# A change to a kernel

A Trainium2 kernel in raw Bass for eight cores. Each change is traced through the code before it is run; then its result is given, and at the end why.

## The inputs

From the reference program:

~~~python
kernel_name = 'mk_conv_seq_d2_conv_nchw64_r2_8c1685'
~~~

The reference program's inputs, by name, type and shape, before any split over the cores:

~~~text
x: float32 [32, 32, 32, 32]
L0_conv_pe_g: float32 [32]
L0_conv_pe_b: float32 [32]
L0_conv_norm1_g: float32 [2, 32]
L0_conv_norm1_b: float32 [2, 32]
L0_conv_qkv_w: float32 [2, 32, 96]
L0_conv_qkv_b: float32 [2, 96]
L0_conv_proj_w: float32 [2, 32, 32]
L0_conv_proj_b: float32 [2, 32]
L0_conv_rpb: float32 [2, 225, 8]
L0_conv_norm2_g: float32 [2, 32]
L0_conv_norm2_b: float32 [2, 32]
L0_conv_fc1_w: float32 [2, 32, 64]
L0_conv_fc1_b: float32 [2, 64]
L0_conv_fc2_w: float32 [2, 64, 32]
L0_conv_fc2_b: float32 [2, 32]
L1_conv_Wg: float32 [16, 32]
L1_conv_bg: float32 [16]
L1_conv_Wz: float32 [32, 16]
L1_conv_bz: float32 [32]
~~~

## The kernel

This version passes the check below. Parts that the changes do not touch are left out, as marked.

~~~python
from contextlib import ExitStack
import numpy as np
import concourse.bass as bass
from concourse import mybir
F32 = mybir.dt.float32
F32R = mybir.dt.float32r
ACT = mybir.ActivationFunctionType
ALU = mybir.AluOpType
AX_X = mybir.AxisListType.X
P = 128
CORES = 8
C, SIDE = 32, 32
QUAD = P // C
IMGS = QUAD
TOK = SIDE * SIDE
WS, SHIFT, NH = 8, 4, 8
HD = C // NH
WTOK = WS * WS
SCALE = HD ** -0.5
HID = 2 * C
CI = C // 2
EPS = 1e-5
HALF = 512
HALVES = TOK // HALF
UNITS0 = (SIDE // WS) * (SIDE // (2 * WS))
GCOL = 32
EXP_AND_LN, GELU = 6, 10
def shape_constants():
# ... lines 29 to 36 left out
    spread = np.zeros((P, QUAD, QUAD, C), f)
    for t in range(QUAD):
        for i in range(QUAD):
            spread[C * t + i, t, i] = 1
    cols["spread"] = spread.reshape(P, QUAD * P)
    cols["eps"] = np.full((P, 1), EPS, f)
    cols["onehot"] = np.tile(np.eye(WTOK, dtype=f), (2, 2))
# ... lines 44 to 53 left out
    ind = np.zeros((P, 4, 2, WTOK), f)
# ... lines 55 to 61 left out
    cols["shift"] = (p[:, None] == (p - x + 16 + x % 16)[None]).astype(f)
    tok = np.arange(WTOK)
    ry, rx = tok // WS >= WS - SHIFT, tok % WS >= WS - SHIFT
    mask = np.zeros((P, 3, WTOK), f)
# ... lines 66 to 68 left out
    cols["mask"] = mask.reshape(P, 3 * WTOK)
    kind_of = 2 * ry + rx
    cls = np.zeros((P, 2, WTOK), f)
    off = np.zeros((P, 3, WTOK), f)
# ... lines 73 to 80 left out
    cols["off"] = off.reshape(P, 3 * WTOK)
# ... lines 82 to 85 left out
    cols["den"] = np.tile(p[:, None] % 32 == CI, (1, C)).astype(f)
# ... lines 87 to 93 left out
def window_pairs():
    y, x = np.divmod(np.arange(WTOK), WS)
    return (y[:, None] - y[None] + WS - 1) * (2 * WS - 1) + x[:, None] - x[None] + WS - 1
def lay_out(w):
# ... lines 98 to 101 left out
    for b in range(2):
        for name, key, at in (("n1g", "norm1_g", 0), ("n1b", "norm1_b", 0), ("n2g", "norm2_g", 0), ("n2b", "norm2_b", 0),
                              ("qb", "qkv_b", 0), ("kb", "qkv_b", C), ("vb", "qkv_b", 2 * C), ("pb", "proj_b", 0),
# ... lines 105 to 123 left out
    biases = np.stack([by_query, by_key], 1).reshape(2, 2, WTOK, NH * WTOK)
    return *beside(cols), biases
def build(nc, x, consts, spans, weights, places, biases, out):
    ctx = ExitStack()
    with ctx:
        def sb(name, shape, dt=F32, where=ctx):
            return where.enter_context(nc.sbuf_tensor(name, shape, dt))
        def sem(name):
            return ctx.enter_context(nc.semaphore(name))
        ps = ctx.enter_context(nc.psum_tensor("ps", [P, 8, HALF], F32))
# ... lines 134 to 136 left out
        def const(name):
            return cst[:, spans[name][0]:spans[name][1]]
        ident, centre = const("ident"), const("centre")
        img4, head8 = const("img4"), const("head8")
        mask = const("mask").rearrange("p (t m) -> p t m", t=3)
# ... lines 142 to 144 left out
        byq = sb("byq", [P, 2, NH * WTOK])
        byk = sb("byk", [P, 2, NH * WTOK])
        bmq = sb("bmq", [P, 4, NH, WTOK], F32R)
        bst = sb("bst", [P, 2, NH * WTOK], F32R)
        sc1 = sb("sc1", [P, 2, 3 * C])
        sc2 = sb("sc2", [P, 2, HID])
        wq = sb("wq", [P, 2, QUAD, C])
        wk = sb("wk", [P, 2, QUAD, C])
        wv = sb("wv", [P, 2, QUAD, C])
        wp = sb("wp", [P, 2, 2, C])
        w1 = sb("w1", [P, 2, 2, QUAD, C])
        w2 = sb("w2", [P, 2, 2, QUAD, C])
        folds = sb("folds", [P, 2, 6])
        def fold(blk, c):
            return folds[:, blk, c:c + 1]
        wg1 = sb("wg1", [P, GCOL])
        wghi = sb("wghi", [P, GCOL], F32R)
        wglo = sb("wglo", [P, GCOL], F32R)
        wgt = sb("wgt", [P, GCOL])
        wgu = sb("wgu", [P, GCOL])
        gw = sb("gw", [P, GCOL], F32R)
        gv = sb("gv", [P, 2, 8, GCOL])
        xq = sb("xq", [P, 2 * IMGS, P])
        hi4 = sb("hi4", [P, TOK], F32R)
        lo4 = sb("lo4", [P, TOK], F32R)
        lop = sb("lop", [P, QUAD, TOK], F32R)
        rop = sb("rop", [P, QUAD, TOK], F32R)
        m16 = sb("m16", [P, 2, 8, 2])
        m8 = sb("m8", [P, 2, 4])
        cr = sb("cr", [4, 2, P], F32R)
        ys = sb("ys", [P, 2, HALF])
        nd2 = sb("nd2", [P, 2, 2 * P])
        rcp = sb("rcp", [P, 2, P])
        tmp = sb("tmp", [P, 2, P])
        res = sb("res", [P, 2, P // SIDE, SIDE])
        sq = sb("sq", [P, HALVES, HALF])
        sd = sb("sd", [P, HALVES, P])
        rs = sb("rs", [P, HALVES, P])
        ge = sb("ge", [P, 2, 2, HALF])
        qm = sb("qm", [P, 2, 4, 2, WTOK], F32R)
        kbx = sb("kbx", [P, 2, 4, NH, WTOK], F32R)
        qx = sb("qx", [P, 2, 2, NH, WTOK])
        keyhot = sb("keyhot", [P, P], F32R)
        cls = sb("cls", [P, P], F32R)
        off = sb("off", [P, 3, WTOK], F32R)
# ... lines 190 to 196 stand in the diff
        mneg = sb("mneg", [P, 2, 32])
        mrow = sb("mrow", [P, 2, 32])
# ... lines 199 to 204 stand in the diff
        s_x = [sem(f"s_x{h}") for h in range(HALVES)]
        s_wts, s_rest, s_bm, s_biask = (
            sem("s_wts"), sem("s_rest"), sem("s_bm"), [sem(f"s_biask{b}") for b in range(2)])
        p_set, p_mask, s_onehot, s_ind, s_gw, s_bq0, s_bk0 = [sem(n) for n in (
            "p_set", "p_mask", "s_onehot", "s_ind", "s_gw", "s_bq0", "s_bk0")]
        s_byk, s_byhi, s_bst = sem("s_byk"), sem("s_byhi"), sem("s_bst")
        s_foldmm, s_fold, s_set = sem("s_foldmm"), sem("s_fold"), sem("s_set")
        s_wset = sem("s_wset")
        (s_cen, s_kept, s_sq, s_var, s_sd, s_rstd, s_bc, s_norm, s_aff, s_f1, s_gelu, s_f2, s_mres) = [
# ... lines 214 to 221 stand in the diff
        n_ops = [sem(f"n_ops{i}") for i in range(QUAD)]
        n_c = [sem(f"n_c{u}") for u in range(HALVES * IMGS)]
        n_first = [sem(f"n_first{n}") for n in range(2)]
        n_xq = [sem(f"n_xq{u}") for u in range(HALVES * IMGS)]
        n_out = [sem(f"n_out{n}") for n in range(2)]
        def after(eng, signal, count):
            if count > 0:
                eng.wait_ge(signal, count)
        def units(n, body):
            for i in range(n):
                body(i // 2, i % 2, lambda off: 0 <= i + off < n)
        varsel = const("varsel")
        spread = const("spread").rearrange("p (t n) -> p t n", t=QUAD)
        def half_cols(t, h):
            return t[:, h * HALF:(h + 1) * HALF]
        def turned(h):
            first = h * HALF + SHIFT * SIDE
            count = min(HALF, TOK - first)
            return [(first, count, 0)] + [(0, HALF - count, count)] * (count < HALF)
        def token_half(n, h):
            return turned(h) if n == 4 else [(h * HALF, HALF, 0)]
        def norm_banks(n, h):
            if h == 0 and n in (2, 4):
                return 2, 2, 2
            if (n, h) == (3, 0):
                return 1, 7, 4
            if (n, h) == (3, 1):
                return 6, 6, 6
            return 2 * h, 2 * h + 1, 4 + h
        def pcen(n, h):
            return ps[:, norm_banks(n, h)[0], :]
        def pvar(n, h):
            return ps[:, norm_banks(n, h)[1], 0:P]
        def pbc(n, h):
            return ps[:, norm_banks(n, h)[2], :]
        def centred(pe, n, h, src):
            for first, count, to in token_half(n, h):
                mm = nc.tensor.matmul(pcen(n, h)[:, to:to + count], centre, src[:, first:first + count], start=True, stop=True)
            mm.then_inc(s_cen[h], 1)
        def variances(pe, n, h):
            pe.wait_ge(s_sq[h], n + 1)
            for t in range(QUAD):
                mm = nc.tensor.matmul(pvar(n, h)[C * t:C * t + C], varsel, sq[:, h, t * P:(t + 1) * P],
                                      start=True, stop=True)
            mm.then_inc(s_var[h], 1)
        def factors(pe, n, h):
            pe.wait_ge(s_rstd[h], n + 1)
            for t in range(QUAD):
                mm = nc.tensor.matmul(pbc(n, h)[:, t * P:(t + 1) * P], spread[:, t], rs[:, h], start=True, stop=True)
            mm.then_inc(s_bc[h], 1)
        def keep_clock(bank, n):
            for _ in range(n):
                nc.tensor.matmul(ps[:, bank, 0:P], centre, centre, start=True, stop=True)
# ... lines 275 to 277 left out
        def deviations(act, n, h):
            act.wait_ge(s_var[h], n + 1)
            nc.scalar.activation(sd[:, h], pvar(n, h), ACT.Ln, bias=const("eps")).then_inc(s_sd[h], 1)
            act.wait_ge(s_sd[h], n + 1)
            nc.scalar.activation(rs[:, h], sd[:, h], ACT.Exp, scale=-0.5).then_inc(s_rstd[h], 1)
        def kept(act, n, h, dst):
            act.wait_ge(s_cen[h], n + 1)
            nc.scalar.activation(half_cols(dst, h), pcen(n, h), ACT.Copy).then_inc(s_kept[h], 1)
# ... lines 286 to 294 left out
            nc.scalar.add_instruction(mybir.InstLoadActFuncSet(name=nc.get_next_instruction_name(), act_func_set_id=number))
        def hidden(h, f):
            return ps[:, 2 + f if h else 3 - f, :]
        def expand(pe, blk, h):
            pe.wait_ge(s_norm[h], 2 * blk + 3)
            for f in range(2):
                nc.tensor.matmul(hidden(h, f), w1[:, blk, f].rearrange("p a b -> p (a b)"),
                                 half_cols(hn, h), start=True, stop=True).then_inc(s_f1[h], 1)
        def gelu(act, blk, h, f):
            act.wait_ge(s_f1[h], 2 * blk + f + 1)
            nc.scalar.activation(ge[:, h, f, :], hidden(h, f), ACT.Gelu,
                                 bias=fold(blk, 4 + f)).then_inc(s_gelu[h], 1)
        def contract(pe, blk, h):
            pe.wait_ge(s_gelu[h], 2 * blk + 2)
            for f in range(2):
                mm = nc.tensor.matmul(ps[:, 4 + h, :], w2[:, blk, f].rearrange("p a b -> p (a b)"), ge[:, h, f, :],
                                      start=(f == 0), stop=(f == 1))
            mm.then_inc(s_f2[h], 1)
        def mlp_residual(dve, blk, h):
            dve.wait_ge(s_f2[h], blk + 1)
            bank = ps[:, 4 + h, :]
            if blk == 1:
                for first, count, to in turned(h):
                    own = xb[:, first:first + count]
                    op = nc.vector.scalar_tensor_tensor(own, bank[:, to:to + count], v("f2b1"), own, ALU.add, ALU.add)
                op.then_inc(s_mres[h], 1)
                return
            bank, from_rows, to_rows = [t.rearrange("p (y x) -> p y x", x=SIDE) for t in (bank, half_cols(xa, h), half_cols(xb, h))]
            for x0, x1, tx in ((SHIFT, SIDE, 0), (0, SHIFT, SIDE - SHIFT)):
                op = nc.vector.scalar_tensor_tensor(to_rows[:, :, tx:tx + x1 - x0], bank[:, :, x0:x1], v("f2b0"),
                                                    from_rows[:, :, x0:x1], ALU.add, ALU.add)
            op.then_inc(s_mres[h], 1)
        def strip(blk, it):
            if blk == 0:
                return [(0, WS, WS * it)]
            if it < SIDE // WS - 1:
                return [(0, WS, WS * it + SHIFT)]
            return [(0, SHIFT, SIDE - SHIFT), (SHIFT, SHIFT, 0)]
        pq = ps[:, 0, 0:P].rearrange("p (w n) -> p w n", w=2)
        pvv = ps[:, 0, P:2 * P].rearrange("p (i g e d) -> p i g e d", i=IMGS, e=2, d=HD)
        pk = ps[:, 0, 2 * P:3 * P].rearrange("p (w n) -> p w n", w=2)
        EXP_BANKS = (1, 4, 5, 7)
# ... lines 337 to 346 stand in the diff
        def masked_kind(u):
            if u < UNITS0:
                return None
            it, k = divmod(u % UNITS0, 2)
            return (1, 2)[k] if it == SIDE // WS - 1 else (None, 0)[k]
        def bias_query_loads(u):
            return 16 * ((0, 0) if u < UNITS0 else (2, 4) if u < 2 * UNITS0 - 2 else (4, 8))[u % 2]
        def pairs(tile, b, a):
            return tile[:, b].rearrange("p (w a) x n -> p w a x n", a=2)[:, :, a]
        def half_of(blk, u):
            return (u % UNITS0 // 2) // 2 if blk == 0 else min(u % UNITS0 // 2, 1)
        def att_tensor(pe, u0, n, mlp, ahead, src):
            blk = u0 // n
            end = u0 + n
            def values(u, b, keyed):
# ... lines 362 to 376 stand in the diff
                if at == 0:
                    pe.wait_ge(a_qm, u + 1)
                    pe.wait_ge(a_kb, 2 * u + 1)
                    after(pe, s_biask[b], bias_query_loads(u))
                if at == 2:
                    pe.wait_ge(a_kb, 2 * u + 2)
                    if u == u0:
                        pe.wait_ge(a_kbd, blk + 1)
                after(pe, a_red, 4 * u + at - 1)
                nc.tensor.matmul(ps[:, 2 + at % 2, :], qm[:, b, t].rearrange("p j n -> p (j n)"),
                                 kbx[:, b, t].rearrange("p h m -> p (h m)"), start=True, stop=True).then_inc(a_mx, 1)
            def exp_scores(u, b):
                pe.wait_ge(a_k32, u + 1)
                pe.wait_ge(a_qx, u + 1)
                after(pe, a_exp, 4 * u)
                for w in range(2):
                    for i in range(IMGS):
                        r = slice(C * i, C * i + C)
                        nc.tensor.matmul(ps[WTOK * w:WTOK * w + WTOK, EXP_BANKS[i], :], k32[r, b, w],
                                         qx[r, b, w].rearrange("p h n -> p (h n)"), start=True, stop=False)
                kind = masked_kind(u)
                for i in range(IMGS):
                    o = ps[:, EXP_BANKS[i], :]
                    nc.tensor.matmul(o, keyhot[:], bst[:, blk], start=False, stop=False)
                    if kind is not None:
                        nc.tensor.matmul(o, cls[:], off[:, kind].unsqueeze(1).broadcast_to([P, NH, WTOK]),
                                         start=False, stop=False)
                    if i == 0:
                        pe.wait_ge(a_mxx, u + 1)
                    nc.tensor.matmul(o, ind[:, i], mxx[:, b].rearrange("p h n -> p (h n)"),
                                     start=False, stop=True).then_inc(a_s, 1)
            def sums(u, b):
# ... lines 409 to 433 stand in the diff
                                              start=True, stop=True)
                mm.then_inc(a_pr, 1)
            values(u0, 0, u0)
            queries_keys(u0, 0)
            ahead(0)
            pe.wait_ge(a_vx, u0 + 1)
            queries_keys(u0 + 1, 1)
            if blk == 0:
                keep_clock(7, 4)
            for at in range(2):
                if blk == 1:
                    pe.wait_ge(s_gelu[1], at + 1)
                max_scores(u0, 0, at)
            ahead(1)
            max_scores(u0, 0, 2)
            max_scores(u0, 0, 3)
            if blk == 0:
                keep_clock(7, 4)
            ahead(2)
            ahead(3)
            if blk == 1:
                pe.wait_ge(s_mres[1], 1)
            for u in range(u0, end):
                b = u % 2
                if u == end - 1:
                    pe.wait_ge(a_red, 4 * end)
                    pe.wait_ge(a_res, u0 + n // 2)
                    centred(pe, mlp, 0, src)
                exp_scores(u, b)
                if u == u0:
                    ahead(4)
                if u + 1 < end:
                    max_scores(u + 1, 1 - b, 0)
                    max_scores(u + 1, 1 - b, 1)
                else:
                    pe.wait_ge(s_kept[0], mlp + 1)
                    variances(pe, mlp, 0)
                if u + 2 < end:
                    queries_keys(u + 2, b)
                if u + 1 < end:
                    max_scores(u + 1, 1 - b, 2)
                if u > u0:
                    denominators(u - 1, 1 - b)
                if u + 1 < end:
                    values(u + 1, 1 - b, min(u + 3, end))
                    max_scores(u + 1, 1 - b, 3)
# ... lines 480 to 487 stand in the diff
            keep_clock(5, 5)
            contract(pe, blk, 0)
            keep_clock(5, 6)
            project(end - 1, 1, end)
        def att_scalar(act, u0, n, mlp, ahead):
            blk = u0 // n
            end = u0 + n
            def queries(u, b):
                act.wait_ge(a_qk, u + 1)
                after(act, a_qm, u - 1)
                after(act, a_qx, u - 1)
                nc.scalar.activation(q32[:, b], pq, ACT.Identity, bias=fold(blk, 0)).then_inc(a_q32, 1)
            def keys(u, b):
                after(act, a_s, 4 * u - 4)
                after(act, a_kb, 2 * u - 2)
                if u == u0 + 2:
                    act.wait_ge(a_kbd, blk + 1)
                nc.scalar.activation(k32[:, b], pk, ACT.Identity, bias=fold(blk, 1)).then_inc(a_k32, 1)
            def max_queries(u, b):
                act.wait_ge(a_q32, u + 1)
                after(act, a_mx, 4 * u - 4)
                for a in range(2):
                    for j in range(2):
                        r = slice(64 * a + C * j, 64 * a + C * j + C)
                        op = nc.scalar.activation(pairs(qm, b, a)[r, :, j], q32[r, b], ACT.Copy)
                op.then_inc(a_qm, 1)
            def exps(u, b, i):
                after(act, a_pv, u - 1)
                act.wait_ge(a_s, 4 * u + i + 1)
                nc.scalar.activation(ex[:, b, i, :], ps[:, EXP_BANKS[i], :], ACT.Exp).then_inc(a_exp, 1)
            def values(u, b):
                act.wait_ge(a_v, u + 1)
                after(act, a_pv, u - 1)
                for w in range(2):
                    r = slice(64 * w, 64 * w + 64)
                    for e in range(2):
                        at = 8 * e + HD * w
                        op = nc.scalar.activation(
                            vx[r, b].rearrange("p i (g e) c -> p i g e c", e=2)[:, :, :, e, at:at + HD],
                            pvv[r, :, :, e], ACT.Copy)
                op.then_inc(a_vx, 1)
# ... lines 529 to 535 stand in the diff
            max_queries(u0, 0)
            ahead(0)
            queries(u0 + 1, 1)
            keys(u0 + 1, 1)
            max_queries(u0 + 1, 1)
            ahead(1)
            ahead(2)
            for u in range(u0, end):
                b = u % 2
                if u == end - 1:
                    squares(act, mlp, 0)
                    kept(act, mlp, 0, hn)
                for i in range(IMGS):
                    exps(u, b, i)
# ... lines 550 to 555 stand in the diff
                    max_queries(u + 2, b)
# ... lines 557 to 562 stand in the diff
            table(EXP_AND_LN)
        def att_vector(dve, u0, n, tokens, mlp, ahead):
            rows = tokens[:].rearrange("p (y x) -> p y x", x=SIDE)
            blk = u0 // n
            end = u0 + n
            def spread(u, b):
                dve.wait_ge(a_q32, u + 1)
                after(dve, a_s, 4 * u - 4)
                nc.vector.tensor_tensor(
                    qx[:, b], q32[:, b].unsqueeze(2).broadcast_to([P, 2, NH, WTOK]),
                    head8.unsqueeze(1).unsqueeze(3).broadcast_to([P, 2, NH, WTOK]), ALU.mult).then_inc(a_qx, 1)
            def first_keys(u):
                dve.wait_ge(a_k32, u + 1)
                after(dve, a_mx, 4 * u)
                r = slice(64, P)
                nc.vector.tensor_tensor(
                    pairs(kbx, 0, 1)[r], k32[r, 0].unsqueeze(2).broadcast_to([64, 2, NH, WTOK]),
                    head8[r].unsqueeze(1).unsqueeze(3).broadcast_to([64, 2, NH, WTOK]), ALU.mult).then_inc(a_kbd, 1)
            def maxima(u, b, at):
                t = TILES[at]
                dve.wait_ge(a_mx, 4 * u + at + 1)
                nc.vector.tensor_reduce(mneg[:, b, NH * t:NH * t + NH],
                                        ps[:, 2 + at % 2, :].rearrange("p (h m) -> p h m", h=NH), AX_X, ALU.max,
                                        negate=True).then_inc(a_red, 1)
            def max_spread(u, b):
                dve.wait_ge(a_red, 4 * u + 4)
                nc.vector.transpose(mrow[:, b], mneg[:, b]).then_inc(a_mt, 1)
                dve.wait_ge(a_mt, u + 1)
                after(dve, a_s, 4 * u - 4)
                nc.vector.tensor_tensor(mxx[:, b].rearrange("p h (s n) -> p (h s) n", s=2),
# ... lines 593 to 604 stand in the diff
                for w in range(2):
                    window = ppr(u)[:, w, :].rearrange("p (r s) -> p r s", s=WS)
                    for r, count, y in strip(blk, it):
                        at = rows[:, y:y + count, 16 * b + 8 * w:16 * b + 8 * w + 8]
                        op = nc.vector.scalar_tensor_tensor(at, window[:, r:r + count], fold(blk, 3), at,
                                                            ALU.add, ALU.add)
                op.then_inc(a_res, 1)
            ahead(0)
            first_keys(u0)
            if blk == 0:
                spread(u0, 0)
            for at in range(4):
                maxima(u0, 0, at)
                if at == 1:
                    ahead(1)
            max_spread(u0, 0)
            if blk == 1:
                spread(u0, 0)
            ahead(2)
            for u in range(u0, end):
                b = u % 2
                if u - 3 >= u0:
# ... lines 627 to 643 stand in the diff
            nc.vector.tensor_tensor(ots[:, 1], nd[:, 1], rden[:, 1], ALU.mult).then_inc(a_ots, 1)
            residual(end - 2)
            mlp_residual(dve, blk, 0)
            residual(end - 1)
# ... lines 648 to 662 stand in the diff
                after(pool, a_mx, 4 * u - 4)
                pool.wait_ge(a_hs, staged)
                after(pool, a_ots, u - 3)
                for a in range(1 if u == u0 else 2):
                    r = slice(64 * a, 64 * a + 64)
                    nc.gpsimd.tensor_tensor(
                        pairs(kbx, b, a)[r], k32[r, b].unsqueeze(2).broadcast_to([64, 2, NH, WTOK]),
                        head8[r].unsqueeze(1).unsqueeze(3).broadcast_to([64, 2, NH, WTOK]), ALU.mult)\
                        .then_inc(a_kb, 2 if u == u0 else 1)
            def normalise(u, b, spreads):
                pool.wait_ge(a_kb, 2 * spreads)
# ... lines 674 to 697 stand in the diff
        set_steps, pool_steps = [0], [0]
        def settle(dve, op):
            set_steps[0] += 1
            op.then_inc(s_set, 1)
            dve.wait_ge(s_set, set_steps[0])
        def pool_settle(pool, op):
            pool_steps[0] += 1
            op.then_inc(p_set, 1)
            pool.wait_ge(p_set, pool_steps[0])
        def pfold(blk):
            return ps[:, 6 + blk, 0:64]
        def fold_product(blk, to, w, vector):
            for i in range(QUAD):
                mm = nc.tensor.matmul(pfold(blk)[C * i:C * i + C, to:to + 1], w, vector, start=True, stop=True)
            return mm
        def fold_tensor(blk):
            nc.tensor.matmul(pfold(blk)[:, 16:16 + C], const("sel")[0:C, :], v(f"rp{blk}")[0:C, :], start=True, stop=True)
            for c in range(3):
                fold_product(blk, c, v(f"rq{blk}")[0:C, c * C:(c + 1) * C], v(f"n1b{blk}")[0:C])
            for f in range(2):
                mm = fold_product(blk, 4 + f, v(f"r1{blk}")[0:C, f * C:(f + 1) * C], v(f"n2b{blk}")[0:C])
            mm.then_inc(s_foldmm, 1)
        def fold_values(pe, blk):
            pe.wait_ge(s_fold, blk + 1)
            fold_product(blk, 8, v(f"rp{blk}")[0:C, :], folds[0:C, blk, 2:3]).then_inc(s_foldmm, 1)
        def fold_vector(dve, blk):
            dve.wait_ge(s_foldmm, blk + 1)
            for j in range(2):
                nc.vector.tensor_scalar(wp[:, blk, j, :], pfold(blk)[:, 16:16 + C], const("jsel")[:, j:j + 1], None, ALU.mult)
            nc.vector.tensor_scalar(fold(blk, 0), pfold(blk)[:, 0:1], v(f"qb{blk}"), SCALE, ALU.add, ALU.mult)
            for c, name in ((1, "kb"), (2, "vb"), (4, "f1b0_"), (5, "f1b1_")):
                op = nc.vector.tensor_scalar(fold(blk, c), pfold(blk)[:, c:c + 1], v(f"{name}{blk}"), None, ALU.add)
            op.then_inc(s_fold, 1)
        def fold_last(dve, blk):
            dve.wait_ge(s_foldmm, blk + 3)
            nc.vector.tensor_scalar(fold(blk, 3), pfold(blk)[:, 8:9], v(f"pb{blk}"), None, ALU.add).then_inc(s_fold, 1)
        def weights_pool(pool, blk):
            nc.gpsimd.tensor_scalar(sc1[:, blk, 0:C], v(f"rq{blk}")[:, 0:C], v(f"n1g{blk}"), SCALE, ALU.mult, ALU.mult)
            nc.gpsimd.tensor_scalar(sc1[:, blk, C:3 * C], v(f"rq{blk}")[:, C:3 * C], v(f"n1g{blk}"), 0.0, ALU.mult, ALU.add)
            pool_settle(pool, nc.gpsimd.tensor_scalar(sc2[:, blk], v(f"r1{blk}"), v(f"n2g{blk}"), 0.0, ALU.mult, ALU.add))
            own = img4.unsqueeze(2).broadcast_to([P, QUAD, C])
            nc.gpsimd.tensor_tensor(wq[:, blk], sc1[:, blk, 0:C].unsqueeze(1).broadcast_to([P, QUAD, C]), own, ALU.mult)
            nc.gpsimd.tensor_tensor(wk[:, blk], sc1[:, blk, C:2 * C].unsqueeze(1).broadcast_to([P, QUAD, C]), own, ALU.mult)
            nc.gpsimd.tensor_tensor(wv[:, blk], sc1[:, blk, 2 * C:3 * C].unsqueeze(1).broadcast_to([P, QUAD, C]), own, ALU.mult)
# ... lines 742 to 747 left out
        def attention_zeros(pool):
            pool_settle(pool, nc.gpsimd.memset(vx[:].rearrange("p b t h e -> p (b t h e)"), 0.0))
            for j in range(2):
                for e in range(2):
                    at = 16 + 8 * e + HD * j
                    op = nc.gpsimd.memset(vx[64 * j:64 * j + 64].rearrange("p b t (g e) c -> p (b t) g e c", e=2)
                                          [:, :, :, e, at:at + HD], 1.0)
            return op
        def attention_onehots(dve):
            settle(dve, nc.vector.memset(qm[:].rearrange("p b t x n -> p (b t x n)").bitcast(F32), 0.0))
            dve.wait_ge(s_const, CONST_LOADED)
            nc.vector.tensor_copy(keyhot[:], const("onehot"))
            for a in range(2):
                other = slice(64 - 64 * a, 128 - 64 * a)
                one = const("onehot")[other].unsqueeze(1).broadcast_to([64, 4, 2 * WTOK])
                op = nc.vector.tensor_copy(
                    qm[other].rearrange("p b (w a) x n -> p (b w) a (x n)", a=2)[:, :, a], one)
            op.then_inc(s_onehot, 1)
        def bias_masked(kind):
# ... lines 767 to 769 left out
            return nc.gpsimd.tensor_tensor(
                to, plain, mask[:, kind].unsqueeze(1).broadcast_to([P, NH, WTOK]), ALU.add)
        def bias_high(act):
            act.wait_ge(s_byk, 64)
            nc.scalar.activation(bst[:], byk[:], ACT.Copy).then_inc(s_byhi, 1)
# ... lines 775 to 777 left out
        def bias_by_query(act):
            act.wait_ge(s_bq0, 32)
            for a in range(2):
                other = slice(64 - 64 * a, 128 - 64 * a)
                op = nc.scalar.activation(
                    kbx[other].rearrange("p b (w a) h m -> p (b w) a (h m)", a=2)[:, :, a],
                    byq[other, 0].unsqueeze(1).broadcast_to([64, 4, NH * WTOK]), ACT.Copy)
            op.then_inc(s_bk0, 1)
        def bias_rows(sp, b, ws, kind):
            for a in range(2):
                other = slice(64 - 64 * a, 128 - 64 * a)
                to = kbx[other].rearrange("p b (w a) h m -> p b a w (h m)", a=2)[:, b, a, ws]
                biases_of = bmq[other, kind].rearrange("p h m -> p (h m)").unsqueeze(1)\
                    .broadcast_to([64, ws.stop - ws.start, NH * WTOK])
                sp.dma_start(to.bitcast(F32), biases_of.bitcast(F32)).then_inc(s_biask[b], 16)
        def value_weights(pool):
            pool_settle(pool, nc.gpsimd.tensor_tensor(wg1[:], v("wg"), const("gone"), ALU.add))
            pool_settle(pool, nc.gpsimd.tensor_copy(wghi[:], wg1[:]))
            pool_settle(pool, nc.gpsimd.tensor_tensor(wglo[:], wg1[:], wghi[:].bitcast(F32), ALU.subtract))
            gp = const("gpart")
# ... lines 798 to 800 left out
        def split(dve, h):
            dve.wait_ge(s_mres[h], 2)
            for first, count, to in turned(h):
                at = h * HALF + to
                op = nc.vector.tensor_copy(hi4[:, at:at + count], xb[:, first:first + count])
            op.then_inc(n_hi, 1)
            dve.wait_ge(n_hi, h + 1)
            for first, count, to in turned(h):
                at = h * HALF + to
                op = nc.vector.tensor_tensor(lo4[:, at:at + count], xb[:, first:first + count],
                                             hi4[:, at:at + count].bitcast(F32), ALU.subtract)
            op.then_inc(n_lo, 1)
# ... lines 813 to 820 left out
        py = ps[:, 6, :]
        pnum, pden = ps[:, 7, 0:P], ps[:, 7, P:2 * P]
        pg = ps[:, 7, 2 * P:4 * P].rearrange("p (m c) -> p m c", m=BLOCKS)
        pm = ps[0:QUEUED, 7, 2 * P:3 * P]
# ... lines 825 to 828 left out
        def one_of(step, every, count):
            i, rest = divmod(step, every)
            return i if rest == 0 and 0 <= i < count else None
# ... lines 832 to 839 left out
        def nl_tensor(pe):
            def max_scores(m):
# ... lines 842 to 848 left out
                scores(ps[:, m % 3, :], lop[0:P - 1], rop[0:P - 1], i, *block_and_half(m)).then_inc(n_mx, 1)
# ... lines 850 to 859 left out
            def values(i):
                pe.wait_ge(n_cr, 2 * i + 1)
                for m in range(BLOCKS):
                    mm = nc.tensor.matmul(pg[:, m, :], lop[:, i, m * P:(m + 1) * P], gw[:], start=True, stop=True)
                mm.then_inc(n_g, 1)
            def exp_scores(e):
# ... lines 866 to 869 left out
                scores(ps[:, 3 + e % 3, :], lop, rop, u // 2, nb, u % 2).then_inc(n_s, 1)
            def sums(u, q):
# ... lines 872 to 875 left out
                for s in range(QUEUED):
                    nb = QUEUED * q + s
                    mm = nc.tensor.matmul(py[C * s:C * s + C, :], gv[:, u // 2 % 2, nb, :], e3[:, nb, :],
                                          start=(q == 0), stop=(q == 1))
                mm.then_inc(n_pv, 1)
            def finish(u):
# ... lines 882 to 886 left out
                for o, w in ((pnum, v("wz")), (pden, const("den"))):
                    for q in range(QUAD):
                        mm = nc.tensor.matmul(o[C * q:C * q + C, :], w, ys[:, u % 2, q * P:(q + 1) * P],
                                              start=True, stop=True)
                mm.then_inc(n_z, 1)
# ... lines 892 to 909 left out
        def add_tokens(engine, u):
            t = tmp[:, u % 2, :].rearrange("p (y x) -> p y x", x=SIDE)
            own = xq[:, u, :].rearrange("p (y x) -> p y x", x=SIDE)
            for x0, x1 in ((0, SIDE - SHIFT), (SIDE - SHIFT, SIDE)):
                tx = (x0 + SHIFT) % SIDE
                op = engine.tensor_tensor(res[:, u % 2, :, tx:tx + x1 - x0], t[:, :, x0:x1], own[:, :, x0:x1], ALU.add)
            return op
        def nl_vector(dve):
            def maxima(m):
# ... lines 919 to 921 left out
                nc.vector.tensor_reduce(m16[:, i % 2, nb, half:half + 1], ps[:, m % 3, :], AX_X,
# ... lines 923 to 930 left out
            def invert_sums(u, part):
                at = part * P // 2
                if part == 0:
                    dve.wait_ge(n_nd, u + 1)
                    after(dve, n_tmp, u - 1)
                nc.vector.reciprocal(rcp[:, u % 2, at:at + P // 2], nd2[:, u % 2, P + at:P + at + P // 2])\
                    .then_inc(n_rcp, 1)
            def finish_last(u):
                dve.wait_ge(n_z, u + 1)
                after(dve, n_tmp, u - 1)
                nc.vector.reciprocal(rcp[:, u % 2, :], pden).then_inc(n_rcp, 1)
# ... lines 942 to 948 left out
            def rest():
                split(dve, 1)
# ... lines 951 to 953 left out
                for step in range(AHEAD - 1, STEPS):
                    if step < SCORES:
                        maxima(step)
                    for part in range(2):
                        if (u := one_of(step - LEAD - FINISH_AT - 1 - 2 * part, BLOCKS, PARTS - 1)) is not None:
                            invert_sums(u, part)
                finish_last(PARTS - 1)
            return maxima, rest
        def nl_scalar(act):
            def shift_rows(u):
                act.wait_ge(n_mt, u + 1)
                nc.scalar.activation(cr[:, u % 2, :], pm, ACT.Copy).then_inc(n_cr, 1)
            def copy_values(i):
                act.wait_ge(n_g, i + 1)
                after(act, n_pv, 4 * (i - 1))
                nc.scalar.activation(gv[:, i % 2], pg, ACT.Copy).then_inc(n_gv, 1)
            def copy_sums(u):
                act.wait_ge(n_pv, 2 * u + 2)
                after(act, n_z, u - 1)
                nc.scalar.activation(ys[:, u % 2, :], py, ACT.Copy).then_inc(n_y, 1)
            def copy_result(u):
                act.wait_ge(n_z, u + 1)
                after(act, n_tmp, u - 1)
                nc.scalar.activation(nd2[:, u % 2, :], ps[:, 7, 0:2 * P], ACT.Copy).then_inc(n_nd, 1)
            act.wait_ge(n_hi, 2)
            for part in ((rop, 0, hi4), (rop, 1, hi4)), ((lop, 0, hi4),):
                first_operands(lambda out, at: nc.scalar.activation(out, at, ACT.Copy), 1, part, n_first[1])
            for step in range(STEPS):
                e = step - LEAD
                if 0 <= e < SCORES:
                    act.wait_ge(n_s, e + 1)
                    after(act, n_pv, e // QUEUED - 1)
                    nc.scalar.activation(e3[:, e % BLOCKS, :], ps[:, 3 + e % 3, :], ACT.Exp).then_inc(n_exp, 1)
# ... lines 987 to 1009 left out
        def nl_sync(sp):
# ... lines 1011 to 1025 left out
            def store(u):
                sp.wait_ge(n_res, u + 1)
                for q in range(QUAD):
                    y = image_rows(u, q)
                    sp.dma_start(out[u // 2, :, y:y + ROWS, :], res[C * q:C * q + C, u % 2]).then_inc(n_out[u % 2], 16)
# ... lines 1031 to 1078 left out
        def _(pool):
# ... lines 1080 to 1085 left out
            def between(u):
                if u == 0:
                    pool.wait_ge(s_bm, 32)
                pool.wait_ge(a_kb, 2 * min(u + 3, UNITS0))
# ... lines 1090 to 1093 left out
            pool.wait_ge(a_ots, UNITS0)
            value_weights(pool)
            pool.wait_ge(s_gw, 1)
            def rows_beside(u):
                tile, i = ((lop, 1.0), (rop, 0.0))[u % 2], u // 2
                if i < IMGS:
                    pool.wait_ge(a_kb, 2 * min(UNITS0 + u + 3, 2 * UNITS0))
                    pool.wait_ge(a_hs, min(UNITS0 + u + 4, 2 * UNITS0))
                    pool.wait_ge(a_ots, UNITS0 + max(u - 1, 0))
# ... lines 1103 to 1107 left out
        def _(pe):
# ... lines 1109 to 1141 left out
            pe.wait_ge(a_res, UNITS0)
# ... lines 1143 to 1165 left out
            pe.wait_ge(a_res, 2 * UNITS0)
# ... lines 1167 to 1182 left out
        def _(act):
# ... lines 1184 to 1200 left out
            nc.scalar.activation(cls[:], const("cls"), ACT.Copy)
            nc.scalar.activation(off[:], const("off").rearrange("p (t n) -> p t n", t=3), ACT.Copy)
            nc.scalar.activation(ind[:], const("ind").rearrange("p (t n) -> p t n", t=4), ACT.Copy).then_inc(s_ind, 1)
# ... lines 1204 to 1237 left out
        def _(dve):
# ... lines 1239 to 1261 left out
            split(dve, 0)
# ... lines 1263 to 1290 left out
~~~

## The check

Each version is built for the chip and then run in the instruction-level simulator with its race detector on. The run must end, and the outputs must be finite and agree with the reference within bounds. A version can fail by a data race, a semaphore race, a deadlock, NaN or inf, wrong values, a read of memory that it has not written, or a refusal by the build. The simulator fills memory that was never written with NaN and refuses most reads of bytes that still belong to an earlier tile. The race detector takes semaphore waits and drains, with what follows from them, as order. Queue order serves between TensorE's matmuls and transposes, except in the row-tile case below; on another engine it does not order a compute instruction's write after an earlier compute instruction's read, whatever the distance. It also counts as data races, when nothing orders them, two engines on one PSUM bank and 32-partition quadrant, reads included; two matmuls from different row tiles of one tiling mode into one bank and quadrant; and two Pool instructions in which different Q7 cores both read or both write the same 16 partitions, the cores being counted from each operand's start partition. A wait on an engine's compute instruction covers its earlier compute instructions. Most reads of SBUF or PSUM bytes last written under another tensor's name are refused, padding included.

## Change 1, to the kernel above

~~~diff
--- before.py
+++ after.py
@@ -190,7 +190,7 @@
         ind = sb("ind", [P, 4, P], F32R)
         vx = sb("vx", [P, 2, 4, NH, 32])
         hn = sb("hn", [P, TOK])
-        hs = sb("hs", [P, 2, P])
+        hs = sb("hs", [P, 3, P])
         q32 = sb("q32", [P, 2, 2, WTOK])
         k32 = sb("k32", [P, 2, 2, WTOK])
         mxx = sb("mxx", [P, 2, NH, WTOK], F32R)
@@ -199,6 +199,7 @@
         ex = sb("ex", [P, 2, 4, HALF])
         e3 = ex[:].rearrange("p b t n -> p (b t) n")
         nd = sb("nd", [P, 2, 4, WTOK])
+        lden = sb("lden", [P, 4 * WTOK])
         rden = sb("rden", [P, 2, 4, WTOK])
         ots = sb("ots", [P, 2, 4, WTOK])
         s_const = sem("s_const")
@@ -214,8 +215,8 @@
             [sem(f"s_{n}{h}") for h in range(HALVES)]
             for n in "cen kept sq var sd rstd bc norm aff f1 gelu f2 mres".split()]
         (a_hs, a_qk, a_v, a_q32, a_k32, a_qm, a_kb, a_qx, a_vx, a_mx, a_red, a_mt, a_mxx, a_s, a_exp,
-         a_pv, a_nd, a_den, a_rden, a_ots, a_pr, a_res, a_kbd) = [sem("a_" + n) for n in (
-             "hs qk v q32 k32 qm kb qx vx mx red mt mxx s exp pv nd den rden ots pr res kbd".split())]
+         a_pv, a_nd, a_den, a_ld, a_rden, a_ots, a_pr, a_res, a_kbd) = [sem("a_" + n) for n in (
+             "hs qk v q32 k32 qm kb qx vx mx red mt mxx s exp pv nd den ld rden ots pr res kbd".split())]
         (n_hi, n_lo, n_mx, n_red, n_m8, n_mt, n_cr, n_g, n_gv, n_s, n_exp, n_pv, n_y, n_z, n_nd, n_rcp, n_tmp,
          n_res, n_zero) = [sem("n_" + n) for n in (
              "hi lo mx red m8 mt cr g gv s exp pv y z nd rcp tmp res zero".split())]
@@ -337,10 +338,7 @@
         TILES = (0, 2, 1, 3)
         def last_of_block(u):
             return u % UNITS0 == UNITS0 - 1
-        def po(u):
-            return ps[:, 7 if last_of_block(u) else 6, 0:256]
-        def pdn(u):
-            return ps[:, 1, 0:256] if last_of_block(u) else ps[:, 6, 256:512]
+        po, pdn = ps[:, 6, 0:256], ps[:, 6, 256:512]
         def ppr(u):
             bank, at = (6, 0) if last_of_block(u) else (0, 3 * P)
             return ps[:, bank, at:at + P].rearrange("p (w n) -> p w n", w=2)
@@ -362,15 +360,15 @@
                 pe.wait_ge(a_hs, u + 1)
                 pe.wait_ge(a_k32, keyed)
                 after(pe, a_vx, u)
-                nc.tensor.matmul(ps[:, 0, P:2 * P], hs[:, b, :], wv[:, blk].rearrange("p i c -> p (i c)"),
+                nc.tensor.matmul(ps[:, 0, P:2 * P], hs[:, u % 3, :], wv[:, blk].rearrange("p i c -> p (i c)"),
                                  start=True, stop=True).then_inc(a_v, 1)
             def queries_keys(u, b):
                 pe.wait_ge(a_hs, u + 1)
                 after(pe, a_k32, u)
                 after(pe, a_vx, min(u - 1, end) if u > u0 + 1 else u)
                 after(pe, a_res, u - 4)
-                nc.tensor.matmul(ps[:, 0, 0:P], wq[:, blk].rearrange("p i c -> p (i c)"), hs[:, b, :], start=True, stop=True)
-                nc.tensor.matmul(ps[:, 0, 2 * P:3 * P], wk[:, blk].rearrange("p i c -> p (i c)"), hs[:, b, :],
+                nc.tensor.matmul(ps[:, 0, 0:P], wq[:, blk].rearrange("p i c -> p (i c)"), hs[:, u % 3, :], start=True, stop=True)
+                nc.tensor.matmul(ps[:, 0, 2 * P:3 * P], wk[:, blk].rearrange("p i c -> p (i c)"), hs[:, u % 3, :],
                                  start=True, stop=True).then_inc(a_qk, 1)
             def max_scores(u, b, at):
                 t = TILES[at]
@@ -409,25 +407,23 @@
                 pe.wait_ge(a_exp, 4 * u + 4)
                 pe.wait_ge(a_vx, u + 1)
                 after(pe, a_nd, u)
-                after(pe, a_rden, u - 1)
+                after(pe, a_ld, u)
                 for i in range(IMGS):
                     for e in range(2):
                         for g in range(4):
                             h = 2 * g + e
-                            mm = nc.tensor.matmul(po(u)[32 * g:32 * g + 32, WTOK * i:WTOK * i + WTOK], vx[:, b, i, h, :],
+                            mm = nc.tensor.matmul(po[32 * g:32 * g + 32, WTOK * i:WTOK * i + WTOK], vx[:, b, i, h, :],
                                                   ex[:, b, i, WTOK * h:WTOK * h + WTOK], start=(e == 0), stop=(e == 1))
                 mm.then_inc(a_pv, 1)
             def denominators(u, b):
                 pe.wait_ge(a_nd, u + 1)
-                if not last_of_block(u):
-                    after(pe, a_rden, u)
-                nc.tensor.matmul(pdn(u), const("shift"), nd[:, b].rearrange("p i n -> p (i n)"),
+                nc.tensor.matmul(pdn, const("shift"), nd[:, b].rearrange("p i n -> p (i n)"),
                                  start=True, stop=True).then_inc(a_den, 1)
             def project(u, b, valued):
                 pe.wait_ge(a_ots, u + 1)
                 pe.wait_ge(a_vx, valued)
-                if last_of_block(u):
-                    pe.wait_ge(a_rden, u)
+                if not last_of_block(u):
+                    after(pe, a_res, u)
                 for w in range(2):
                     for i in range(IMGS):
                         mm = nc.tensor.matmul(ppr(u)[C * i:C * i + C, w, :], wp[:, blk, w, :], ots[:, b, i, :],
@@ -480,8 +476,8 @@
                 sums(u, b)
                 if u - 2 >= u0:
                     project(u - 2, b, min(u + 2, end))
+            denominators(end - 1, 1)
             factors(pe, mlp, 0)
-            denominators(end - 1, 1)
             expand(pe, blk, 0)
             pe.wait_ge(a_res, end - 2)
             project(end - 2, 0, end)
@@ -529,7 +525,15 @@
             def sums_copy(u, b):
                 act.wait_ge(a_pv, u + 1)
                 after(act, a_ots, u - 1)
-                nc.scalar.activation(nd[:, b].rearrange("p i n -> p (i n)"), po(u), ACT.Copy).then_inc(a_nd, 1)
+                nc.scalar.activation(nd[:, b].rearrange("p i n -> p (i n)"), po, ACT.Copy).then_inc(a_nd, 1)
+            def invert_sums(u, b):
+                act.wait_ge(a_den, u + 1)
+                after(act, a_rden, u)
+                nc.scalar.activation(lden[:], pdn, ACT.Ln).then_inc(a_ld, 1)
+                act.wait_ge(a_ld, u + 1)
+                after(act, a_ots, u - 1)
+                nc.scalar.activation(rden[:, b].rearrange("p i n -> p (i n)"), lden[:], ACT.Exp, scale=-1.0)\
+                    .then_inc(a_rden, 1)
             queries(u0, 0)
             keys(u0, 0)
             values(u0, 0)
@@ -550,6 +554,8 @@
                 if u + 2 < end:
                     queries(u + 2, b)
                     keys(u + 2, b)
+                if u > u0:
+                    invert_sums(u - 1, 1 - b)
                 if u + 1 < end:
                     values(u + 1, 1 - b)
                 if u + 2 < end:
@@ -557,6 +563,7 @@
                 if u == end - 1:
                     deviations(act, mlp, 0)
                 sums_copy(u, b)
+            invert_sums(end - 1, 1)
             table(GELU)
             for f in range(2):
                 gelu(act, blk, 0, f)
@@ -593,12 +600,6 @@
                                         mrow[:, b].unsqueeze(1).broadcast_to([P, 2 * NH, 32]),
                                         const("hsel").unsqueeze(2).broadcast_to([P, 2 * NH, 32]),
                                         ALU.mult).then_inc(a_mxx, 1)
-            def reciprocals(u, b):
-                dve.wait_ge(a_den, u + 1)
-                if u + 2 < end:
-                    dve.wait_ge(a_nd, u + 2)
-                after(dve, a_ots, u - 1)
-                nc.vector.reciprocal(rden[:, b].rearrange("p i n -> p (i n)"), pdn(u)).then_inc(a_rden, 1)
             def residual(u):
                 it, b = divmod(u - u0, 2)
                 dve.wait_ge(a_pr, u + 1)
@@ -627,17 +628,13 @@
                     residual(u - 3)
                 if u == u0:
                     ahead(3)
-                if u - 2 >= u0:
-                    reciprocals(u - 2, b)
                 if u + 1 < end:
                     spread(u + 1, 1 - b)
                     for at in range(4):
                         maxima(u + 1, 1 - b, at)
                     max_spread(u + 1, 1 - b)
-            reciprocals(end - 2, 0)
             residual(end - 3)
             normalised(dve, mlp, 0, hn)
-            reciprocals(end - 1, 1)
             dve.wait_ge(a_rden, end)
             dve.wait_ge(a_nd, end)
             dve.wait_ge(a_ots, end - 1)
@@ -648,15 +645,17 @@
         def att_pool(pool, u0, n, normed, norm, between):
             rows = normed[:].rearrange("p (y x) -> p y x", x=SIDE)
             blk = u0 // n
-            def stage(u, b, it):
+            def stage(u, it, keyed):
                 pool.wait_ge(s_norm[half_of(blk, u)], norm + 1)
-                after(pool, a_qk, u - 1)
-                after(pool, a_v, u - 1)
+                pool.wait_ge(a_kb, keyed)
+                after(pool, a_qk, u - 2)
+                after(pool, a_v, u - 2)
+                x = 16 * (u % 2)
                 for w in range(2):
-                    window = hs[:, b, 64 * w:64 * w + 64].rearrange("p (r s) -> p r s", s=WS)
+                    window = hs[:, u % 3, 64 * w:64 * w + 64].rearrange("p (r s) -> p r s", s=WS)
                     for r, count, y in strip(blk, it):
                         op = nc.gpsimd.tensor_copy(window[:, r:r + count],
-                                                   rows[:, y:y + count, 16 * b + 8 * w:16 * b + 8 * w + 8])
+                                                   rows[:, y:y + count, x + 8 * w:x + 8 * w + 8])
                 op.then_inc(a_hs, 1)
             def spread(u, b, staged):
                 pool.wait_ge(a_k32, u + 1)
@@ -674,24 +673,23 @@
                 pool.wait_ge(a_rden, u + 1)
                 pool.wait_ge(a_nd, u + 1)
                 nc.gpsimd.tensor_tensor(ots[:, b], nd[:, b], rden[:, b], ALU.mult).then_inc(a_ots, 1)
-            stage(u0, 0, 0)
-            stage(u0 + 1, 1, 0)
+            stage(u0, 0, 2 * u0)
+            stage(u0 + 1, 0, 2 * u0)
             spread(u0, 0, u0 + 2)
             spread(u0 + 1, 1, u0 + 2)
-            pool.wait_ge(a_kb, 2 * u0 + 4)
-            stage(u0 + 2, 0, 1)
+            stage(u0 + 2, 1, 2 * u0 + 4)
             def unit(i, k, inside):
                 u = u0 + 2 * i + k
                 last = u0 + n
+                keyed = 2 * min(u + 2, last)
                 if inside(-2):
-                    normalise(u - 2, k, u + 2 if inside(1) else last)
+                    normalise(u - 2, k, min(u + 2, last))
+                if inside(3):
+                    stage(u + 3, i + 1 + k, keyed)
+                if inside(2):
+                    spread(u + 2, k, min(u + 4, last))
                 else:
-                    pool.wait_ge(a_kb, 2 * u + 4)
-                if inside(2):
-                    spread(u + 2, k, u + 3)
-                if inside(3):
-                    pool.wait_ge(a_kb, 2 * u + 6)
-                    stage(u + 3, 1 - k, i + 1 + k)
+                    pool.wait_ge(a_kb, keyed)
                 between(u - u0)
             units(n, unit)
             normalise(u0 + n - 2, 0, u0 + n)
~~~

### Trace

1. Hunks in order.
 - `hs` grows from 2 to 3 slots.
 - `lden` [P, 256] and semaphore `a_ld` are new.
 - `po`, `pdn` are fixed to bank 6 (columns 0:256, 256:512). The last unit of a block formerly used banks 7 and 1.
 - PE `values`/`queries_keys` index `hs` by u%3.
 - `sums` waits `a_ld` u instead of `a_rden` u-1. `denominators` drops its `a_rden` wait. `project` drops `a_rden` and gains `a_res` u.
 - The tail puts `denominators(end-1)` before `factors`.
 - ACT gains `invert_sums` (Ln, then Exp with scale -1); DVE loses `reciprocals`.
 - Pool `stage` gets a `keyed` wait and three slots, and runs before `spread(u+2)`.

2. Space and names. Growth is 512 + 1024 bytes per partition. The total cannot be formed because `cst` is left out, and the growth is small. `lden` is written by the Ln before the Exp reads it, and every `hs` slot is staged before PE reads it behind `a_hs` u+1.

3. `hs` slots. UNITS0 = 4*2 = 8. `stage(u)` waits `a_qk` and `a_v` at u-2, which are the counts of unit u-3, the former owner of slot u%3. First trips: 0, 1, 2 take fresh slots; `stage(3)` waits 1, the count of unit 0. Middle: `stage(5)` overwrites slot 2 after count 3 (unit 2). Block 1: `stage(8)`, slot 2, waits 6 (unit 5); `stage(10)`, slot 1, waits 8 (unit 7). In coordinates, u+3 with u=2i+k has it = i+1+k and x = 16*(u%2): u=0 gives unit 3, it 1, x 16; u=1 gives unit 4, it 2, x 0. Both match.

4. Pool core mapping. `spread` on partitions 64:128 runs on cores counted from its start partition, while full-width copies use cores 4-7 there. Is each switch ordered by a wait? `stage(u+3)` waits `a_kb` 2*min(u+2,last), all spreads through u+1. `spread(u+2)` waits `a_hs` min(u+4,last), which covers `stage(u+3)`, and `a_ots` u-1, which covers `normalise(u-2)`. In the prologue `stage(u0+2)` waits 2*u0+4, and block 1 begins with 16, exactly the spreads of block 0. `between(u)` waits 2*min(u+3, 8), after `spread(u+2)`. The next spread follows either a newer `stage` or `normalise(u-1)`, each awaited. At u=1, `spread(3)` now waits `a_hs` 5, issued after `between(0)`, a firmer order than before. The bodies inside `between` are partly left out.

5. Bank 6 between PE and ACT. Iteration u on PE: `denominators(u-1)` waits `a_nd` u, so the copy of `po` has finished. The only other PE write there before the Ln is `sums(u)`, held by `after(pe, a_ld, u)`. `invert_sums(u-1)` raises `a_ld` to u. Then `sums_copy(u)` reads after `a_pv`, and PE returns to bank 6 only after `a_nd` u+1. For u=8, `a_ld` 8 comes from `invert_sums(7)`. Both writers of this bank are held at every trip.

6. Last unit. `project(end-1)` writes bank 6 columns 0:128. It waits `a_ots` end, which DVE raises after `dve.wait_ge(a_rden, end)`. That implies the Ln and the copy are over, so the dropped `a_rden` wait was spare. `residual(7)` reads bank 6; `pe.wait_ge(a_res, UNITS0)` is kept ahead of block 1. Banks 1 and 7 now hold only exp scores for the last unit, whose reads precede `sums` through `a_exp` 4u+4.

7. Waits lost with `reciprocals`: does `normalise(u)` still write `ots[b]` after `project(u-2)` read it? It has no `a_pr` wait. Formerly DVE's residual order supplied it. Now `a_rden` u+1 follows `a_den` u+1. `denominators(u)` stands in PE iteration u+1, `project(u-2)` at the end of iteration u. A wait on the later PE instruction covers the earlier. Example: `normalise(4)`; `denominators(4)` is in iteration 5, `project(2)` in iteration 4. The DVE write for end-1 follows `residual(end-3)`, which waited on `project(end-3)`. The order now arrives through PE.

8. `nd`, `rden`, `lden` reuse. `sums_copy(u)` waits `a_ots` u-1; that `normalise(u-2)` waited on `a_rden`, hence on `a_den`, so both readers are done. `rden[b]` is rewritten after `a_ots` u-1. `lden` is rewritten after `a_rden` u and read after `a_ld` u+1, so the ACT self-hazards have real waits.

9. Bank 0. `project(u)` waits `a_res` u, so `residual(u-1)` has finished with the same columns. ACT readers of bank 0 are covered by `a_vx` min(u+4,end) for project(u). `values(end-1)` in iteration end-2 follows `max_scores(end-1, 2)`, which waits on `maxima(end-1, 0)`; DVE issues that after `residual(end-5)`, the latest possible bank 0 reader then. No collision.

10. Could the new order hang? In iteration u PE issues `denominators(u-1)` before `values(u+1)`; ACT does `invert_sums(u-1)` before its `values(u+1)`. `denominators(u-1)` needs `sums_copy(u-1)`, from the previous ACT iteration. ACT's `a_ots` u-2 comes from Pool unit u-1 and needs `a_rden` u-2 from ACT iteration u-2. `stage(4)` now precedes `spread(3)` and needs `s_norm[1]`; DVE `ahead(3)` runs in iteration 0, while unit 3's keys are needed from iteration 2. In the tail, ACT does deviations, `sums_copy(7)`, `invert_sums(7)`; PE does `denominators(7)`, then `factors`, whose `s_rstd` is already on its way. `project(end-2)` waits for `residual(end-3)`, which DVE issues before `normalised`. Every chain runs backwards.

11. Values. `shift` picks rows base+16+x%16; `attention_zeros` sets exactly those 16 denominator columns to 1.0 across e and j, so all 128 rows of `pdn` are positive. With the maximum subtracted, each sum is about 1 or more, so Ln is finite. Exp(-Ln d) gives 1/d. The Trainium skill's page "ScalarE: Activation LUTs" says one set holds both exp and ln and that exp is off by at most about 165 ULP, near 2e-5 relative, a small error. `invert_sums(end-1)` precedes `table(GELU)`. Operands are PSUM to SBUF fp32 on ScalarE, which is legal.

12. Weighing. No fault was found. Remaining doubts are the unseen `between`/`ahead` bodies, the space total and tolerance after two blocks. The riskiest new access is `denominators` and the Ln in bank 6 beside `sums`, closed by `after(pe, a_ld, u)`; next is the `ots` overwrite, closed through `a_den`. The forecast is that the version passes.

Verdict before the run: it passes the check (chance of passing: 85 in 100).

### Result

The version passed the check. It also gave the right result on a Trainium2 chip.

## Why change 1 passed

A near version failed with a data race:

~~~text
PsumBankConflict: PSUM bank conflict (core 0): PE WRITE(ps) and the earlier DVE READ(ps) both use PSUM bank 0, partitions 0-31, and nothing orders them: the earlier instruction is DVE instruction #94 and engine PE is only synchronized with DVE instructions through #92.
[cut]
~~~

From that version to this one:

~~~diff
--- before.py
+++ after.py
@@ -423,4 +423,6 @@
                 pe.wait_ge(a_ots, u + 1)
                 pe.wait_ge(a_vx, valued)
+                if not last_of_block(u):
+                    after(pe, a_res, u)
                 for w in range(2):
                     for i in range(IMGS):
~~~

The tightest place is PSUM bank 0. `project(u)` writes the columns that DVE's `residual(u-1)` reads, for every unit but a block's first and last. The old code ordered them indirectly: `project` waits `a_ots` u+1, Pool's `normalise(u)` waits `a_rden` u+1, and in the loop DVE issued `reciprocals(u)` after `residual(u-1)`. The exception is unit end-2, whose reciprocals came before `residual(end-3)`; there PE's own `pe.wait_ge(a_res, end - 2)` gives the order, before and after the change. The change moves the inversion to ACT, whose `a_rden` says nothing about the residual. `if not last_of_block(u): after(pe, a_res, u)` restores the order, since `a_res` reaches u when `residual(u-1)` is done.

The near version lacks just those lines. Its message reports a PE write against DVE instruction #94 in bank 0, with PE synchronized only through #92. It names no helper, but the one added wait stands before the writes of `project` and counts residuals, which points to a `project` write against a `residual` read. The rule is in the message and in the Trainium skill's PSUM page: two engines may not use one bank and 32-partition quadrant unordered, reads included. In bank 6, `after(pe, a_ld, u)` holds `sums(u)` until ACT's Ln has read `pdn`; removing that line was not run.

The trace in hindsight. The forecast was right. Step 9 decided it: `a_res` u means `residual(u-1)` has finished, which is exactly what the near version lacks. That step did not say that the removed DVE `reciprocals` had supplied this order for the units inside the loop. It still closed the risk with the right line, and its `values(end-1)` case recounts correctly. Step 10 leaned on the unseen `ahead` bodies, step 4 left the `between` bodies open, and step 11's row formula used the unprinted `x`. The result settles the doubts on space, deadlock and tolerance for the check, and the chip run gave the right result too.

To carry over. When work moves from one engine to another, list each wait whose semaphore the old engine raised, and check what earlier work of that engine, such as PSUM reads, it also ordered; each such order needs a wait of its own or another chain.
